# A change to a kernel

A Trainium2 kernel in raw Bass. Each change is traced through the code before it is run; then its result is given, and at the end why.

## The inputs

From the reference program:

~~~python
kernel_name = 'mk_xattn_ffn_d2_seqx_r8_8b9961'
~~~

The reference program's inputs, by name, type and shape:

~~~text
x: float32 [32, 64, 512]
ctx_4096: float32 [32, 64, 512]
mask_1x1xSxS2_ff0: float32 [1, 1, 64, 64]
L0_xattn_Wq_w: float32 [512, 512]
L0_xattn_Wq_b: float32 [512]
L0_xattn_Wk_w: float32 [512, 512]
L0_xattn_Wk_b: float32 [512]
L0_xattn_fn_w: float32 [512]
L0_xattn_qn_w: float32 [512]
L0_xattn_kn_w: float32 [512]
L0_ffn_c1_w: float32 [16, 512]
L0_ffn_c2_w: float32 [1792, 16]
L0_ffn_w1: float32 [1792, 512]
L0_ffn_w2t: float32 [1792, 512]
L1_xattn_Wq: float32 [4096, 512]
L1_xattn_Wk: float32 [1024, 512]
L1_xattn_Wv: float32 [1024, 512]
L1_xattn_Wo: float32 [512, 4096]
L1_xattn_q_norm_w: float32 [128]
L1_xattn_k_norm_w: float32 [128]
L1_ffn_weight: float32 [512, 512]
L1_ffn_bias: float32 [512]
L1_ffn_centroids: float32 [64, 512]
L1_ffn_assignments: int32 [512]
~~~

## The kernel

This version passes the check below. Parts that the changes do not touch are left out, as marked.

~~~python
from contextlib import ExitStack
import numpy as np
import concourse.bass as bass
from concourse import mybir
F32 = mybir.dt.float32
F32R = mybir.dt.float32r
BF16 = mybir.dt.bfloat16
F16 = mybir.dt.float16
I32 = mybir.dt.int32
ALU = mybir.AluOpType
ACT = mybir.ActivationFunctionType
AX = mybir.AxisListType
P = 128
D = 512
KD = D // P
ROWS = 2048
S = 64
CHUNK = 512
TPC = CHUNK // P
NCH = ROWS // CHUNK
NT = ROWS // P
# ... lines 22 to 32 left out
G = H // KVH
NCL = 64
LN_EPS = 1e-5
L0_EPS = 1e-6
# ... lines 37 to 45 left out
LOW_DOWN = 2.0 ** -24
# ... lines 47 to 54 left out
class Prep:
    def __init__(self, nc, ctx, mem):
        self.m = mem
        sem = lambda n: ctx.enter_context(nc.semaphore(n))
# ... lines 59 to 61 left out
    def dve_stats(self, dve, p, cn, tiles=range(TPC)):
        m = self.m
        for t in tiles:
            ins = dve.bn_stats(m.ln_st[:, t, :], m.x[:, bass.ts(cn * TPC + t, D)])
# ... lines 66 to 69 left out
        dve.memset(m.ln_ve[:, :], LN_EPS)
        for t in range(TPC):
            ins = dve.bn_aggr(m.ln_mv[:, t, :], m.ln_st[:, t, :])
        ins.then_inc(self.var, 1)
        dve.wait_ge(self.var, 3 * p + 2)
        dve.tensor_scalar(m.ln_nm[:, :], m.ln_mv[:, :, 0], -1.0, None, ALU.mult)
        dve.tensor_scalar(m.ln_ve[:, :], m.ln_mv[:, :, 1], LN_EPS, ACT_UP ** -2, ALU.add, ALU.mult).then_inc(self.var, 1)
    def pool_rstd(self, pool, p):
        m = self.m
        pool.wait_ge(self.var, 3 * p + 3)
        pool.tensor_tensor(m.ln_rs[:, :], m.ln_ve[:, :], m.neg_half[:, 0:TPC], ALU.pow).then_inc(self.rstd, 1)
        pool.wait_ge(self.rstd, p + 1)
        pool.tensor_tensor(m.ln_sh[:, :], m.ln_nm[:, :], m.ln_rs[:, :], ALU.mult).then_inc(self.shift, 1)
    def dve_norm(self, dve, p, cn):
        m = self.m
        dve.wait_ge(self.rstd, p + 1)
        for t in range(TPC):
            ins = dve.tensor_scalar(m.xln[:, t, :], m.x[:, bass.ts(cn * TPC + t, D)], m.ln_mv[:, t, 0:1],
                                    m.ln_rs[:, t:t + 1], ALU.subtract, ALU.mult)
        ins.then_inc(self.norm, 1)
    def act_norm(self, act, p, cn):
# ... lines 91 to 93 left out
        for t in range(TPC):
            ins = act.activation(m.xln[:, t, :], m.x[:, bass.ts(cn * TPC + t, D)], ACT.Identity, bias=m.ln_sh[:, t:t + 1],
                                 scale=m.ln_rs[:, t:t + 1])
# ... lines 97 to 108 left out
    def dve_lo(self, dve, p, banks, xT_hi, xT_lo, ks=range(KD)):
        for k in ks:
            dve.wait_ge(self.hi, p * KD + k + 1)
            dve.tensor_tensor(xT_lo[:, k, :], banks[k][:, :], xT_hi[:, k, :], ALU.subtract).then_inc(self.lo, 1)
# ... lines 113 to 116 left out
def persistent(nc, ctx):
    m = Mem()
    sb = lambda n, s, d=F32: ctx.enter_context(nc.sbuf_tensor(n, s, d))
    m.x = sb("x_res", [P, NT * D])
# ... lines 121 to 125 left out
    m.neg_half = sb("neg_half", [P, TPC * G])
    m.ln_st, m.ln_mv = sb("ln_st", [P, TPC, 6]), sb("ln_mv", [P, TPC, 2])
    m.ln_ve, m.ln_rs = sb("ln_ve", [P, TPC]), sb("ln_rs", [P, TPC])
    m.ln_nm, m.ln_sh = sb("ln_nm", [P, TPC]), sb("ln_sh", [P, TPC])
# ... lines 130 to 134 left out
    m.bank = [ctx.enter_context(nc.psum_tensor(f"bank{i}", [P, 512], F32)) for i in range(8)]
    return m
def l0_attention(nc, ctx, m, prep, fw, a):
    l0 = Mem()
    sb = lambda n, s, d=F32: ctx.enter_context(nc.sbuf_tensor("a0_" + n, s, d))
    a0_sems = []
    def sem(n):
        a0_sems.append(nc.alloc_semaphore("a0_" + n))
        return a0_sems[-1]
    bq_bank, bk_bank, bxT, b_prep, bqT, bkT, b_s, b_att = m.bank
    b_pT = b_s[:, P:2 * P]
    RING = 4
    w_raw = [m.x[:, (NT - 8 + 4 * n) * D:(NT - 4 + 4 * n) * D].rearrange("p (k f) -> p k f", k=KD)
             for n in range(2)]
    big = sb("big", [P, 4 * KD * D + 2 * KD * CHUNK + 2 * RING * D], F32R)
# ... lines 150 to 152 left out
    f_hi, f_lo = (big[:, 6 * KD * D + h * RING * D:6 * KD * D + (h + 1) * RING * D] for h in range(2))
# ... lines 154 to 160 left out
    xn, cw, kn, qb, kb = (wide[:, n * D:(n + 1) * D] for n in range(5))
    cT_raw = [wide[:, n * D:(n + 1) * D].rearrange("p (k f) -> p k f", k=KD) for n in (5, 6)]
    fnw_T = sb("fnw_T", [P, KD])
    xT_hi, cT_hi, qT_hi, kT_hi = (xT4_hi[:, :, n * P:(n + 1) * P] for n in range(4))
    xT_lo, cT_lo, qT_lo, kT_lo = (xT4_lo[:, :, n * P:(n + 1) * P] for n in range(4))
    qnw = kn
# ... lines 167 to 178 stand in the diff
    x_in, c_in_, cT_in, rows0_in = sem("x_in"), sem("ctx_in"), sem("ctxT_in"), sem("rows0_in")
    wait_x = lambda eng, n: eng.wait_ge(x_in, n * 16) if n else eng.wait_ge(rows0_in, 32)
    wait_c = lambda eng, n: eng.wait_ge(c_in_, n * 16) if n else eng.wait_ge(rows0_in, 32)
    w1_in = [sem("w1_in0"), sem("w1_in1")]
    ident_ok, off_ok, half_ok = sem("ident_steps"), sem("off_ok"), sem("half_ok")
# ... lines 184 to 195 stand in the diff
    s_wmx, s_wmT, s_w1s = sem("w1_max_steps"), sem("w1_max_ps"), sem("w1_scaled")
    c1_raw = fw.c1_raw[:, :, :].rearrange("p k f -> p (k f)")
    MAX_AT = {n: n - 1 for n in range(1, 5)}
    SPLIT_AT = {n: n - 6 for n in range(6, 14)}
    STAT_AT = {5 + t: t for t in range(TPC)}
    ROOT_AT = 9
    NORM_AT = {NT - 6 + t: t for t in range(TPC)}
    PREP_AT = {NT - 5 + t: t for t in range(TPC)}
# ... lines 204 to 207 left out
    x_rows, c_rows = a.x.rearrange("(n p) d -> n p d", p=P), a.ctx.rearrange("(n p) d -> n p d", p=P)
    def run(body, tail=None):
        def go(eng):
            body(0, first=True)
            for n in range(1, NT - 2):
                body(n)
            body(NT - 2, ahead=False)
            body(NT - 1, ahead=False, project=False)
            if tail:
# ... lines 217 to 230 stand in the diff
        sp.dma_start(w_raw[0], a.l0_wq).then_inc(wq_in, 16)
        sp.dma_start(bk, a.l0_bk.partition_broadcast(P)).then_inc(const_in, 16)
# ... lines 233 to 240 stand in the diff
        sp.wait_ge(c_zero, 2)
        for n in range(3):
            sp.dma_start(fw.c1_raw[:, :, 32 * n:32 * n + RANK], a.c1).then_inc(c_in, 16)
            sp.dma_start(fw.c2_raw[32 * n:32 * n + RANK, :], a.c2).then_inc(c_in, 16)
        for n in range(2, NT):
# ... lines 246 to 252 stand in the diff
        pool.wait_ge(ident_ok, 1)
        pool.affine_select(out=m.ident[:, :], in_=m.ident[:, :], compare_op=ALU.not_equal, fill=1.0, base=0,
                           pattern=[[-1, P]], channel_multiplier=1).then_inc(ident_ok, 1)
        pool.memset(m.ones[:, :], 1.0).then_inc(half_ok, 1)
# ... lines 257 to 260 left out
        def weigh(n):
            wait_c(pool, n)
            if n:
                pool.wait_ge(s_fl, n)
# ... lines 265 to 279 stand in the diff
                               ALU.subtract).then_inc(s_fl, 1)
        def features_T(n):
# ... lines 282 to 306 stand in the diff
                split_c1_c2()
        def split_w1(s):
            cols = bass.ts(s, W1P // 2)
# ... lines 310 to 323 stand in the diff
            pool.wait_ge(ch_ok, 2)
            pool.tensor_tensor(fw.c1_lo[:, :, :], fw.c1_raw[:, :, :], fw.c1_hi[:, :, :], ALU.subtract).then_inc(cl_ok, 1)
            pool.wait_ge(cl_ok, 1)
            pool.tensor_tensor(fw.c2st[64:96, :], fw.c2_raw[64:96, :], fw.c2st[64:96, :], ALU.subtract).then_inc(cl_ok, 1)
            pool.wait_ge(cl_ok, 2)
        run(body)(pool)
# ... lines 330 to 335 stand in the diff
                act.wait_ge(s_qss, n - 1)
# ... lines 337 to 343 stand in the diff
                act.wait_ge(s_att, n - RING + 1)
            act.copy(f_hi[:, bass.ts(n % RING, D)], cw[:, :]).then_inc(s_f, 1)
        def rows_T(n):
            act.wait_ge(s_xT, n + 1)
            act.copy(xT_hi[:, :, :], blk(bxT)).then_inc(s_xTh, 1)
        def features_T(n):
            act.wait_ge(cT_in, (n + 1) * 16)
            if n:
                act.wait_ge(s_k, n)
            act.copy(cT_hi[:, :, :], cT_raw[n % 2][:, :, :]).then_inc(s_cTh, 1)
        def key_squares(n):
            act.wait_ge(s_kb, n + 1)
# ... lines 356 to 366 stand in the diff
            act.copy(qT_hi[:, :, :], blk(bqT)).then_inc(s_qTh, 1)
            act.wait_ge(s_kT, n + 1)
            act.copy(kT_hi[:, :, :], blk(bkT)).then_inc(s_kTh, 1)
        def load_w1(n, p):
            if n < 6:
                act.wait_ge(s_wmx, n - 1)
# ... lines 373 to 384 stand in the diff
            t = NORM_AT[n]
            act.wait_ge(prep.shift, 1)
            act.activation(m.xln[:, t, :], m.x[:, bass.ts(t, D)], ACT.Identity, bias=m.ln_sh[:, t:t + 1],
                           scale=m.ln_rs[:, t:t + 1]).then_inc(prep.norm if t == TPC - 1 else s_n0, 1)
        def body(n, first=False, ahead=True, project=True):
            if ahead:
                squares_c(n + 2)
# ... lines 392 to 404 stand in the diff
                rows_T(n + 2)
            if project:
                qk_T(n + 1)
# ... lines 408 to 413 stand in the diff
                act.copy(m.xT_hi[:, :, t * P:(t + 1) * P], blk(b_prep)).then_inc(prep.hi, 1)
            if n in LOAD_AT:
                load_w1(n, LOAD_AT[n])
            if n in SPLIT_AT:
                split_w1(SPLIT_AT[n])
            if n in NORM_AT:
                first_rows(n)
            if project and not ahead:
# ... lines 422 to 425 left out
        act.dma_start(m.x[:, 0:D], x_rows[0]).then_inc(rows0_in, 16)
        act.dma_start(craw[:, 0:D], c_rows[0]).then_inc(rows0_in, 16)
        act.dma_start(fnw, a.l0_fnw.partition_broadcast(P)).then_inc(fnw_in, 16)
        features_T(0)
        act.wait_ge(fnwT_in, 16)
        for k in range(KD):
            act.wait_ge(wk_in[k // 2], 16)
            act.activation(w_hi[1][:, k, :], w_raw[1][:, k, :], ACT.Copy, scale=fnw_T[:, k:k + 1]).then_inc(wh_ok, 1)
        normalise(0)
        squares_c(0)
        rows_T(0)
        act.wait_ge(wq_in, 16)
        for k in range(KD):
# ... lines 439 to 466 stand in the diff
        def key_bias(n):
# ... lines 468 to 482 stand in the diff
        def qk_T(n):
            dve.wait_ge(s_qTh, n + 1)
            dve.tensor_tensor(qT_lo[:, :, :], blk(bqT), qT_hi[:, :, :], ALU.subtract)
            dve.wait_ge(s_kTh, n + 1)
            dve.tensor_tensor(kT_lo[:, :, :], blk(bkT), kT_hi[:, :, :], ALU.subtract).then_inc(s_kTl, 1)
        def attended(n):
            dve.wait_ge(s_att, n + 1)
            dve.wait_ge(s_rden, n + 1)
# ... lines 491 to 511 stand in the diff
                attended(n - 1)
                dve.wait_ge(s_x, n)
            dve.wait_ge(s_p, n + 1)
            dve.reciprocal(rden[:, :], den[:, :]).then_inc(s_rden, 1)
            if project:
                qk_T(n + 1)
            dve.wait_ge(s_pTh, n + 1)
            dve.scalar_tensor_tensor(pT_lo[:, :], b_pT, crs(n), pT_hi[:, :], ALU.mult, ALU.subtract).then_inc(s_pTl, 1)
            if n in STAT_AT:
                prep.dve_stats(dve, 0, 0, [STAT_AT[n]])
            if n in PREP_AT:
# ... lines 523 to 525 left out
                dve.tensor_tensor(m.xT_lo[:, :, cols], blk(b_prep), m.xT_hi[:, :, cols], ALU.subtract)\
# ... lines 527 to 561 left out
        dve.memset(off[S:P, S:P], 0.0).then_inc(off_ok, 1)
        statistics(0)
        for k in range(KD):
# ... lines 565 to 589 stand in the diff
            for k in range(KD):
                ins = pe.transpose(bxT[:, k * P:(k + 1) * P], xn[:, k * P:(k + 1) * P], m.ident[:, :])
            ins.then_inc(s_xT, 1)
        def project_k(n, first=False):
# ... lines 594 to 600 left out
        def project_q(n, first=False):
# ... lines 602 to 608 left out
        def q_T(n):
            pe.wait_ge(s_qb, n + 1)
# ... lines 611 to 613 left out
        def k_T(n):
            pe.wait_ge(s_kn, n + 1)
# ... lines 616 to 618 left out
        def attend(n):
            pe.wait_ge(s_pTl, n + 1)
            pe.wait_ge(s_fl, n + 1)
            pe.wait_ge(s_rden, n + 1)
            row = bass.ts(n % RING, D)
            split_mm(pe, b_att[:, :], pT_hi[:, :], pT_lo[:, :], f_hi[:, row], f_lo[:, row], True, True).then_inc(s_att, 1)
        def body(n, first=False, ahead=True, project=True):
            if project:
# ... lines 627 to 642 left out
            if project:
# ... lines 644 to 653 left out
            if n == NT - 1:
# ... lines 655 to 664 left out
        project_k(0, first=True)
        rows_T(0)
        project_q(0, first=True)
        pe.wait_ge(s_kb, 1)
# ... lines 669 to 675 left out
        run(body, last)(pe)
    l0.sp, l0.pool, l0.act, l0.dve, l0.pe = sp_steps, pool_steps, act_steps, dve_steps, pe_steps
    l0.sems, l0.big, l0.wide = a0_sems, big, wide
    l0.s_q, l0.s_s, l0.s_att, l0.s_x, l0.s_xTl, l0.s_qb, l0.s_kb = s_q, s_s, s_att, s_x, s_xTl, s_qb, s_kb
    l0.s_kTl, l0.s_pTl, l0.s_cw, l0.s_kn, l0.s_qss, l0.w1l_ok, l0.cl_ok = s_kTl, s_pTl, s_cw, s_kn, s_qss, w1l_ok, cl_ok
    return l0
# ... lines 682 to 692 left out
def stage_l0_attention_sparse_ffn(nc, m, prep, fw, r, a):
    with ExitStack() as ctx:
        l0 = l0_attention(nc, ctx, m, prep, fw, a)
        sb = lambda n, s, d=F32: ctx.enter_context(nc.sbuf_tensor("f0_" + n, s, d))
        sem = lambda n: ctx.enter_context(nc.semaphore("f0_" + n))
        bank = m.bank
        i_banks, h_banks, hT_banks, o_banks = bank[0:2], bank[2:4], bank[4:6], bank[6:8]
        low_bank, first_low = bank[7], bank[3]
# ... lines 701 to 704 left out
        w2_hi, w2_lo = l0.big[:, 0:NI * D], l0.big[:, NI * D:2 * NI * D]
# ... lines 706 to 710 left out
        low = sb("low", [RK3, CHUNK], F32R)
        marks = l0.wide[:, 2 * D:2 * D + 2 * QC].bitcast(BF16)
        eq = [marks[:, n * QC:(n + 1) * QC] for n in range(2)]
        rank = [marks[:, (2 + n) * QC:(3 + n) * QC] for n in range(2)]
        small = l0.wide[:, D:D + 128]
# ... lines 716 to 718 left out
        hT_hi, hT_lo = (l0.big[:, 2 * NI * D + e * 2 * CHUNK:2 * NI * D + (e + 1) * 2 * CHUNK]
# ... lines 720 to 723 left out
        s_low, s_lowh, s_lowl = sem("low_ps"), sem("low_hi_ok"), sem("low_ok")
# ... lines 725 to 731 left out
        def _(sp):
            l0.sp(sp)
            sp.wait_ge(l0.w1l_ok, 8)
# ... lines 735 to 741 left out
            for s_read in (l0.s_qb, l0.s_kb, l0.s_kn, l0.s_cw, l0.s_qss):
                sp.wait_ge(s_read, NT)
# ... lines 744 to 750 left out
        def _(pool):
            l0.pool(pool)
# ... lines 753 to 761 left out
            def split_w2(n):
                cols = slice(n * PW, (n + 1) * PW)
                pool.wait_ge(wh_ok, n + 1)
                pool.tensor_tensor(w2_lo[:, cols], raw[n], w2_hi[:, cols], ALU.subtract).then_inc(wl_ok, 1)
            w2_pieces = {(0, 1): [0], (0, 2): [1], (0, 3): [2], (1, 0): [3], (1, 1): [4], (1, 2): [5], (1, 3): [6]}
            def chunk(c, first=False):
                if first:
                    pool.wait_ge(l0.s_att, NT)
                for t in range(TPC):
# ... lines 771 to 775 left out
                    if t == TPC - 3:
                        prep.pool_rstd(pool, c + 1)
# ... lines 778 to 781 left out
        def _(act):
            l0.act(act)
            def low_hi(c, from_bank):
                act.wait_ge(s_low, c + 1)
                act.activation(low[:, :], from_bank[0:RK3, :], ACT.Copy, scale=LOW_DOWN).then_inc(s_lowh, 1)
# ... lines 787 to 796 left out
            def chunk(c, first=False):
                low_hi(c, first_low if first else low_bank)
                if first:
                    act.wait_ge(l0.s_q, NT)
# ... lines 801 to 810 left out
            for g in range(NQ):
                hidden_hi(NT - 1, g)
        @block.vector
        def _(dve):
# ... lines 815 to 836 left out
            def hidden_lo(n, g):
                w = TG[g].stop - TG[g].start
                dve.wait_ge(s_hTh, n * NQ + g + 1)
                dve.tensor_tensor(hT_lo[:, slot(g), :], hT_banks[g % 2][:, 0:w * P].rearrange("p (j s) -> p j s", s=P),
                                  hT_hi[:, slot(g), :], ALU.subtract).then_inc(s_hTl, 1)
            def add_out(n, odd):
# ... lines 843 to 856 stand in the diff
                        find_max(n, q)
                        if before:
                            hidden_lo(n - 1, q)
# ... lines 860 to 864 left out
                    if before:
# ... lines 866 to 873 left out
            for g in range(NQ):
                hidden_lo(NT - 1, g)
# ... lines 876 to 884 left out
            add_out(NT - 1, 1)
        @block.tensor
        def _(pe):
# ... lines 888 to 907 left out
            def block_scores(c, t, n, q, before, first):
                cols = slice(q * QC, (q + 1) * QC)
                if t == 0 and q == 0:
                    pe.wait_ge(s_lowl, c + 1)
                if before or q >= 2:
                    pe.wait_ge(s_eq, n * NQ + q - 1)
                pe.matmul(i_banks[q % 2][:, 0:QC], low[:, t * P:(t + 1) * P], c2st[:, cols], start=True, stop=True).then_inc(s_i, 1)
            def hidden(n, q, t, before):
                rows, cols = slice(t * P, (t + 1) * P), slice(q * QC, (q + 1) * QC)
                if before or q >= 2:
                    pe.wait_ge(s_hm, n * NQ + q - 1)
                elif q == 1:
                    pe.wait_ge(s_lowl, 1)
# ... lines 921 to 929 left out
            def chunk(c, first=False):
                if not first:
                    low_rank(low_bank)
                for t in range(TPC):
                    n, before = c * TPC + t, not (first and t == 0)
                    late_low = t == 0
                    old = dict(odd=(t + 1) % 2, free=not (first and t < 3), split=first and t == 1)
                    for q in range(NQ):
                        if before:
# ... lines 939 to 945 stand in the diff
                            out_rows(n - 1, q - 1, **old)
                    if t == TPC - 1:
                        pe.wait_ge(s_eq, (n + 1) * NQ)
                        pe.wait_ge(s_hTl, n * NQ)
                        prep.pe_transpose(pe, c + 1, prep_banks)
                    if before:
# ... lines 952 to 954 left out
            def while_softmax(pe, part):
                if part == 0:
                    prep.wait_ready(pe, 0)
                    pe.wait_ge(l0.cl_ok, 1)
                    low_rank(first_low)
# ... lines 960 to 969 stand in the diff
            for g in range(NQ):
                hidden_T(NT - 1, g)
                if g >= 1:
                    out_rows(NT - 1, g - 1, 1)
            out_rows(NT - 1, NQ - 1, 1)
        return l0.sems
def stage_l1_attention_gated_ffn(nc, m, prep, r, a, done_sems):
    p0 = NCH
    with ExitStack() as ctx:
        sb = lambda n, s, d=F32: ctx.enter_context(nc.sbuf_tensor("a1_" + n, s, d))
        sem = lambda n: ctx.enter_context(nc.semaphore("a1_" + n))
# ... lines 981 to 1001 left out
        kss, kve, krs = sb("kss", [P, TPC]), sb("kve", [P, TPC]), sb("krs", [P, TPC])
        qss, qve, qrs = sb("qss", [P, TPC * G]), sb("qve", [P, TPC * G]), sb("qrs", [P, TPC * G])
# ... lines 1004 to 1016 left out
        s_kv, s_kvact, s_vl, s_kve, s_krs, s_kn = (sem("kv_ps"), sem("kv_act"), sem("v_ok"), sem("kve_ok"),
                                                   sem("krs_ok"), sem("kn_ok"))
        s_kT, s_kTh, s_kTl = sem("kT_ps"), sem("kT_hi_ok"), sem("kT_ok")
        s_q, s_qact, s_ql, s_qss, s_qve, s_qrs = (sem("q_ps"), sem("q_act"), sem("q_ok"), sem("qss_ps"),
                                                  sem("qve_ok"), sem("qrs_ok"))
# ... lines 1022 to 1041 left out
        bias, col_sel = craw[0][:, 0, :], craw[0][:, 1, :]
# ... lines 1043 to 1048 left out
        gnm, gnm10, gden, grden = gsb("nmx", [P, NT]), gsb("nmx10", [P, NT]), gsb("den", [P, NT]), gsb("rden", [P, NT])
        row_sel, row_gain, hit_any = gsb("row_sel", [P, NT]), gsb("row_gain", [P, NT]), gsb("hit_any", [P, NCL])
# ... lines 1051 to 1065 left out
        dense_tile = lambda n: (n // TPC, bass.ts(n % TPC, P), dense_banks[n % len(dense_banks)])
# ... lines 1067 to 1075 left out
        def run(eng, body):
            for c in range(NCH):
                body(c, 0, fresh=c < NCH - 1)
            with eng.Fori(1, KVH - 1) as g:
                for c in range(NCH):
                    body(c, g)
            for c in range(NCH):
                body(c, KVH - 1, ahead=False, more=c < NCH - 1)
        @block.sync
        def _(sp):
# ... lines 1086 to 1099 left out
            sp.dma_start(bias, a.l1_b.partition_broadcast(P)).then_inc(const_in, 16)
# ... lines 1101 to 1112 left out
            for n in range(NT):
                sp.wait_ge(s_out, n + 1)
                sp.dma_start(out_tiles[n], m.x[:, bass.ts(n, D)]).then_inc(out_in, 16)
            sp.wait_ge(out_in, 16 * NT)
        @block.gpsimd
        def _(pool):
            def add_mask(i, u):
                pool.wait_ge(s_sc, i * 2 + u + 1)
                pool.tensor_tensor(blocks(prob[u][:, :]), blocks(prob[u][:, :]),
                                   mask[:, :].unsqueeze(1).broadcast_to([P, NB, S]), ALU.add).then_inc(s_mk, 1)
            def normalise(i, u):
                pool.wait_ge(s_rden, i * 2 + u + 1)
                pool.tensor_tensor(blocks(prob[u][:, :]), blocks(prob[u][:, :]),
                                   rden[:, u * NB:(u + 1) * NB].unsqueeze(2).broadcast_to([P, NB, S]),
                                   ALU.mult).then_inc(s_p, 1)
            def roots(n):
                pool.wait_ge(s_kve, n + 1)
                pool.tensor_tensor(krs[:, :], kve[:, :], m.neg_half[:, 0:TPC], ALU.pow).then_inc(s_krs, 1)
                pool.wait_ge(s_qve, n + 1)
                pool.tensor_tensor(qrs[:, :], qve[:, :], m.neg_half[:, :], ALU.pow).then_inc(s_qrs, 1)
            def body(c, g, fresh=False, ahead=True, more=True):
# ... lines 1134 to 1136 left out
                if fresh and c < NCH - 2:
                    prep.pool_rstd(pool, p0 + c + 2)
                if not ahead and c >= 1:
                    prep.pool_rstd(pool, pf + c - 1)
                normalise(i, 0)
                normalise(i, 1)
                if more:
                    roots(i + 1)
            prep.pool_rstd(pool, p0 + 1)
            roots(0)
# ... lines 1147 to 1149 left out
            run(pool, body)
            prep.pool_rstd(pool, pf + NCH - 1)
            for n in range(NT):
                xt = m.x[:, bass.ts(n, D)]
                pool.wait_ge(s_t, n + 1)
                pool.wait_ge(s_b, n + 1)
                pool.tensor_tensor(xt, xt, gated[n % TPC], ALU.add).then_inc(s_out, 1)
        @block.scalar
        def _(act):
            def split_q(n):
                act.wait_ge(s_ws, n * 5 + 5)
                act.activation(wq_hi[:, :, :], q_raw, ACT.Copy, scale=wscale[:, 0:1]).then_inc(wqh_ok, 1)
            def split_kv(n):
                act.wait_ge(s_kv, n * NCH * 2)
                for h in range(2):
                    cols = slice(h * HD, (h + 1) * HD)
                    ins = act.activation(wkv_hi[:, :, cols], kv_raw[:, :, cols], ACT.Copy, scale=wscale[:, 1 + h:2 + h])
                ins.then_inc(wkvh_ok, 1)
            def split_o(n):
                act.wait_ge(s_x, n * NCH * TPC + 1)
                act.activation(wo_hi[:, :, :], o_raw, ACT.Copy, scale=wscale[:, 3:4]).then_inc(woh_ok, 1)
            def split_ctx(c):
                act.wait_ge(s_cs, c * 5)
                act.activation(cT_hi[c][:, :, :], craw[c % 2][:, :, :], ACT.Copy, scale=cscale[:, c:c + 1]).then_inc(s_cTh, 1)
            def query(n, j):
                act.wait_ge(s_q, n * G + j + 1)
                act.activation(part(qT_hi, j), blocks(q_banks[j][:, :]), ACT.Copy, scale=SUM_DOWN)
                act.activation(part(q2, j), blocks(q_banks[j][:, :]), ACT.Square, scale=SUM_DOWN).then_inc(s_qact, 1)
            def keys_values(n, b, e):
                act.wait_ge(s_kv, n * 2 + b + 1)
                kv = kv_banks[b][:, :].rearrange("p (t w) -> p t w", t=2)
                act.activation(v_hi[e][:, 2 * b:2 * b + 2, :], kv[:, :, HD:], ACT.Copy, scale=KV_DOWN)
                for u in range(2):
                    ins = act.activation(kn[:, 2 * b + u, :], kv[:, u, 0:HD], ACT.Square, scale=KV_DOWN,
                                         accum_out=kss[:, 2 * b + u:2 * b + u + 1])
                ins.then_inc(s_kvact, 1)
            def keys_T(n):
                act.wait_ge(s_kT, n + 1)
                act.activation(kT_hi[:, :], kT_bank[:, :], ACT.Copy, scale=wqk[:, :]).then_inc(s_kTh, 1)
            def exps(i, u):
                act.wait_ge(s_nm, i * 2 + u + 1)
                for b in range(NB):
                    pt, col = prob[u][:, b * S:(b + 1) * S], u * NB + b
                    ins = act.activation(pt, pt, ACT.Exp, bias=nmx[:, col:col + 1], accum_out=den[:, col:col + 1])
                ins.then_inc(s_e, 1)
            def probs_T(i, u):
                act.wait_ge(s_pT, i * 2 + u + 1)
                act.activation(pT_hi[u][:, :], pT_banks[u][:, :], ACT.Copy, scale=PROB_UP).then_inc(s_pTh, 1)
            def gated_exps(c):
# ... lines 1199 to 1201 left out
                for t in range(TPC):
                    col = slice(c * TPC + t, c * TPC + t + 1)
                    ins = act.activation(ex[c % 2][:, t, :], logits_of(c)[:, t, :], ACT.Exp, scale=logit_inv[:, :],
                                         bias=gnm10[:, col], accum_out=gden[:, col])
                ins.then_inc(s_ge, 1)
            def split_gated():
                act.wait_ge(s_gm, 7)
                act.activation(gw_hi, gw_raw[:, :, :], ACT.Copy, scale=gscale[:, 0:1]).then_inc(gwh_ok, 1)
                act.activation(cent_hi, cent_raw, ACT.Copy, scale=gscale[:, 1:2]).then_inc(gwh_ok, 1)
            def outputs(i, u):
                act.wait_ge(s_pv, i * 2 + u + 1)
                for b in range(2):
                    ins = act.activation(oT_hi[:, u * NB:(u + 1) * NB, b * S:(b + 1) * S], blocks(pv_banks[u][b][:, :]),
                                         ACT.Copy, scale=OUT_DOWN)
                ins.then_inc(s_oTh, 1)
            def body(c, g, fresh=False, ahead=True, more=True):
# ... lines 1218 to 1264 left out
            for k in range(KD):
                act.activation(wq_hi[:, k, :], q_raw[:, k, :], ACT.Copy, scale=wscale[:, 0:1]).then_inc(wqh_ok, 1)
            split_kv(0)
            act.activation(cT_hi[0][:, :, :], craw[0][:, :, :], ACT.Copy, scale=wscale[:, 4:5]).then_inc(s_cTh, 1)
# ... lines 1269 to 1275 left out
            run(act, body)
# ... lines 1277 to 1280 left out
        def _(dve):
# ... lines 1282 to 1326 left out
            def chunk_factors(c, scale, inv):
# ... lines 1328 to 1330 left out
                dve.tensor_scalar(ceps[:, col], scale, scale, L1_EPS * KV_DOWN ** 2, ALU.mult, ALU.mult).then_inc(s_ce, 1)
# ... lines 1332 to 1336 left out
            def split_ctx(c):
                dve.wait_ge(s_cTh, c + 1)
                dve.scalar_tensor_tensor(cT_lo[c][:, :, :], craw[c % 2][:, :, :], cscale[:, c:c + 1], cT_hi[c][:, :, :],
                                         ALU.mult, ALU.subtract).then_inc(s_cTl, 1)
            def split_q(n):
                dve.wait_ge(wqh_ok, n + KD)
                dve.scalar_tensor_tensor(wq_lo[:, :, :], q_raw, wscale[:, 0:1], wq_hi[:, :, :], ALU.mult,
                                         ALU.subtract).then_inc(wql_ok, 1)
# ... lines 1345 to 1351 left out
            def split_o(n):
                dve.wait_ge(woh_ok, n + 1)
                dve.scalar_tensor_tensor(wo_lo[:, :, :], o_raw, wscale[:, 3:4], wo_hi[:, :, :], ALU.mult,
                                         ALU.subtract).then_inc(wol_ok, 1)
            def add_out(c, i, t):
                dve.wait_ge(s_o, i * TPC + t + 1)
                xt = m.x[:, bass.ts(c * TPC + t, D)]
                dve.scalar_tensor_tensor(xt, o_banks[t % 2][:, :], oinv[:, c:c + 1], xt, ALU.mult, ALU.add).then_inc(s_x, 1)
            def query(n, j):
                dve.wait_ge(s_qact, n * G + j + 1)
                dve.scalar_tensor_tensor(part(qT_lo, j), blocks(q_banks[j][:, :]), SUM_DOWN, part(qT_hi, j),
                                         ALU.mult, ALU.subtract).then_inc(s_ql, 1)
            def query_sums(n, tiles=range(TPC)):
                for t in tiles:
                    dve.wait_ge(s_qss, n * TPC + t + 1)
# ... lines 1367 to 1372 left out
                dve.tensor_scalar(qve[:, :], qss[:, :], qeps[:, :], qgain[:, :], ALU.add, ALU.mult).then_inc(s_qve, 1)
            def values(n, b, e):
                dve.wait_ge(s_kvact, n * 2 + b + 1)
                kv = kv_banks[b][:, :].rearrange("p (t w) -> p t w", t=2)
                dve.scalar_tensor_tensor(v_lo[e][:, 2 * b:2 * b + 2, :], kv[:, :, HD:], KV_DOWN, v_hi[e][:, 2 * b:2 * b + 2, :],
                                         ALU.mult, ALU.subtract).then_inc(s_vl, 1)
            def key_squares(c, n):
                dve.tensor_scalar(kve[:, :], kss[:, :], 1.0 / HD, keps[:, c:c + 1], ALU.mult, ALU.add).then_inc(s_kve, 1)
            def keys(n):
                dve.wait_ge(s_krs, n + 1)
# ... lines 1383 to 1385 left out
                ins.then_inc(s_kn, 1)
            def keys_T(n):
                dve.wait_ge(s_kTh, n + 1)
                dve.scalar_tensor_tensor(kT_lo[:, :], kT_bank[:, :], wqk[:, :], kT_hi[:, :],
                                         ALU.mult, ALU.subtract).then_inc(s_kTl, 1)
# ... lines 1391 to 1402 left out
            def probs_T(i, u):
                dve.wait_ge(s_pTh, i * 2 + u + 1)
                dve.scalar_tensor_tensor(pT_lo[u][:, :], pT_banks[u][:, :], PROB_UP, pT_hi[u][:, :],
                                         ALU.mult, ALU.subtract).then_inc(s_pTl, 1)
# ... lines 1407 to 1437 left out
            def gated_split():
                dve.wait_ge(gwh_ok, 1)
                dve.scalar_tensor_tensor(gw_lo, gw_raw[:, :, :], gscale[:, 0:1], gw_hi, ALU.mult, ALU.subtract).then_inc(gwl_ok, 1)
                dve.wait_ge(gwh_ok, 2)
                dve.scalar_tensor_tensor(cent_lo, cent_raw, gscale[:, 1:2], cent_hi, ALU.mult, ALU.subtract).then_inc(gwl_ok, 1)
# ... lines 1443 to 1472 left out
            def gated_rows(n):
                _, _, dn = dense_tile(n)
                xt = m.x[:, bass.ts(n, D)]
# ... lines 1476 to 1480 left out
                dve.scalar_tensor_tensor(xt, bias, row_sel[:, n:n + 1], xt, ALU.mult, ALU.add).then_inc(s_b, 1)
            def body(c, g, fresh=False, ahead=True, more=True):
                i = g * NCH + c
                prepare = fresh and c < NCH - 2
                dve.wait_ge(s_qrs, i + 1)
# ... lines 1486 to 1596 left out
            for k in range(KD):
                dve.wait_ge(wqh_ok, k + 1)
                dve.scalar_tensor_tensor(wq_lo[:, k, :], q_raw[:, k, :], wscale[:, 0:1], wq_hi[:, k, :], ALU.mult,
                                         ALU.subtract).then_inc(wql_ok if k == KD - 1 else wq0_ok, 1)
# ... lines 1601 to 1608 left out
            dve.scalar_tensor_tensor(cT_lo[0][:, :, :], craw[0][:, :, :], wscale[:, 4:5], cT_hi[0][:, :, :], ALU.mult,
                                     ALU.subtract).then_inc(s_cTl, 1)
# ... lines 1611 to 1634 left out
            dve.tensor_tensor(bias, bias, col_sel, ALU.mult).then_inc(s_colsel, 1)
# ... lines 1636 to 1639 left out
        def _(pe):
# ... lines 1641 to 1675 left out
            def query_squares_T(n, t, first=False):
# ... lines 1677 to 1682 left out
                ins.then_inc(s_qss, 1)
            def keys_T(n):
                pe.wait_ge(s_kn, n + 1)
# ... lines 1686 to 1688 left out
            def scores(i, u):
                if u == 0:
                    pe.wait_ge(s_kTl, i + 1)
                    pe.wait_ge(s_ql, (i + 1) * G)
                    pe.wait_ge(s_qve, i + 1)
# ... lines 1694 to 1745 left out
            def body(c, g, fresh=False, ahead=True, more=True):
# ... lines 1747 to 1839 left out
        prep = Prep(nc, ctx, m)
# ... lines 1841 to 1900 left out
~~~

## The check

Each version is built for the chip and then run in the instruction-level simulator with its race detector on. The run must end, and the outputs must be finite and agree with the reference within bounds. A version can fail by a data race, a semaphore race, a deadlock, NaN or inf, wrong values, a read of memory that it has not written, or a refusal by the build. The simulator fills memory that was never written with NaN and refuses most reads of bytes that still belong to an earlier tile.

## Change 1, to the kernel above

~~~diff
--- before.py
+++ after.py
@@ -167,12 +167,11 @@
     sq = m.shared[:, SHARED - D:SHARED]
     prob = sb("prob", [P, P])
     pT_hi, pT_lo = sb("pT_hi", [P, P], F32R), sb("pT_lo", [P, P], F32R)
-    st, mv, ve, rs = sb("ln_st", [P, 6]), sb("ln_mv", [P, 2]), sb("ln_ve", [P, 1]), sb("ln_rs", [P, 1])
-    nm, sh = sb("ln_nm", [P, 1]), sb("ln_sh", [P, 1])
-    css, cve, crs4 = sb("css", [P, 1]), sb("cve", [P, 1]), sb("crs", [P, RING])
+    st, mv2, rs2, sh2 = sb("ln_st", [P, 6]), sb("ln_mv", [P, 2, 2]), sb("ln_rs", [P, 2]), sb("ln_sh", [P, 2])
+    rs, sh = (lambda n: rs2[:, n % 2:n % 2 + 1]), (lambda n: sh2[:, n % 2:n % 2 + 1])
+    css, crs4 = sb("css", [P, 1]), sb("crs", [P, RING])
     crs = lambda n: crs4[:, n % RING:n % RING + 1]
-    kss, kve, krs = sb("kss", [P, 1]), sb("kve", [P, 1]), sb("krs", [P, 1])
-    qss, qve, qrs = sb("qss", [P, 1]), sb("qve", [P, 1]), sb("qrs", [P, 1])
+    kss, krs, qss, qrs = (sb(n, [P, 1]) for n in ("kss", "krs", "qss", "qrs"))
     nmx, den, rden = sb("nmx", [P, 1]), sb("den", [P, 1]), sb("rden", [P, 1])
     const_in, fnw_in, fnwT_in, wq_in = sem("const_in"), sem("fnw_in"), sem("fnwT_in"), sem("wq_in")
     wk_in = [sem(f"wk{k}_in") for k in range(2)]
@@ -184,12 +183,10 @@
     c_zero, c_in, ch_ok, cl_ok = sem("c_zero"), sem("c_in"), sem("c_hi_ok"), sem("c_ok")
     wh_ok, wl_ok, wqk_ok, w1h_ok, w1l_ok = sem("w_hi_ok"), sem("w_lo_ok"), sem("wqk_ok"), sem("w1_hi_ok"), sem("w1_ok")
     s_ve, s_rs, s_sh, s_xn = sem("ln_var_steps"), sem("ln_rs_ok"), sem("ln_shift_ok"), sem("xn_ok")
-    s_css, s_cve, s_crs, s_cw, s_f, s_fl = (sem("css_ok"), sem("cve_ok"), sem("crs_ok"), sem("cw_ok"), sem("f_ok"),
-                                            sem("f_lo_ok"))
+    s_css, s_crs, s_cw, s_f, s_fl = sem("css_ok"), sem("crs_ok"), sem("cw_ok"), sem("f_ok"), sem("f_lo_ok")
     s_xT, s_xTh, s_xTl, s_cTh, s_cTl = sem("xT_ps"), sem("xT_hi_ok"), sem("xT_ok"), sem("cT_hi_ok"), sem("cT_ok")
     s_q, s_k, s_qb, s_kb = sem("q_ps"), sem("k_ps"), sem("qb_ok"), sem("kb_ok")
-    s_kss, s_kve, s_krs, s_kn, s_qss, s_qve, s_qrs = (sem("kss_ok"), sem("kve_ok"), sem("krs_ok"), sem("kn_ok"),
-                                                      sem("qss_ok"), sem("qve_ok"), sem("qrs_ok"))
+    s_kss, s_krs, s_kn, s_qss, s_qrs = sem("kss_ok"), sem("krs_ok"), sem("kn_ok"), sem("qss_ok"), sem("qrs_ok")
     s_qT, s_kT, s_qTh, s_kTh, s_kTl = sem("qT_ps"), sem("kT_ps"), sem("qT_hi_ok"), sem("kT_hi_ok"), sem("qkT_ok")
     s_s, s_nmx, s_p, s_rden = sem("s_ps"), sem("scores_max_steps"), sem("prob_ok"), sem("rden_ok")
     s_pT, s_pTh, s_pTl, s_att, s_x = sem("pT_ps"), sem("pT_hi_ok"), sem("pT_ok"), sem("att_ps"), sem("x_ok")
@@ -217,14 +214,16 @@
                 tail(NT - 1)
         return go
     def sp_steps(sp):
-        def load(n):
+        def load_x(n):
+            if n > 1:
+                sp.wait_ge(x_in, (n - 1) * 16)
+            sp.dma_start(m.x[:, bass.ts(n, D)], x_rows[n]).then_inc(x_in, 16)
+        def load_c(n):
             sp.wait_ge(cT_in, n * 16)
             if n > 1:
-                sp.wait_ge(x_in, (n - 1) * 16)
                 sp.wait_ge(c_in_, (n - 1) * 16)
-            sp.dma_start(m.x[:, bass.ts(n, D)], x_rows[n]).then_inc(x_in, 16)
+            sp.dma_start(cT_raw[n % 2][:, :, :], a.l0_ctxT[n]).then_inc(cT_in, 16)
             sp.dma_start(craw[:, bass.ts(n % 2, D)], c_rows[n]).then_inc(c_in_, 16)
-            sp.dma_start(cT_raw[n % 2][:, :, :], a.l0_ctxT[n]).then_inc(cT_in, 16)
         sp.dma_start(cT_raw[0][:, :, :], a.l0_ctxT[0]).then_inc(cT_in, 16)
         for k in range(2):
             sp.dma_start(w_raw[1][:, 2 * k:2 * k + 2, :], a.l0_wk[:, 2 * k:2 * k + 2, :]).then_inc(wk_in[k], 16)
@@ -233,8 +232,10 @@
         sp.dma_start(bq, a.l0_bq.partition_broadcast(P)).then_inc(const_in, 16)
         sp.dma_start(qnw[:, :], a.l0_qnw.partition_broadcast(P)).then_inc(const_in, 16)
         sp.dma_start(wqk, a.l0_knw.partition_broadcast(P)).then_inc(const_in, 16)
-        load(1)
+        load_c(1)
+        load_x(1)
         sp.wait_ge(const_in, 64)
+        load_x(2)
         for n in range(2):
             sp.dma_start(w1_raw[n], a.w1[:, n * W1P:(n + 1) * W1P]).then_inc(w1_in[n], 16)
         sp.wait_ge(wl_ok, 2 * KD)
@@ -246,7 +247,9 @@
             sp.wait_ge(s_css, n - 1)
             sp.wait_ge(s_cw, n - 1)
             sp.wait_ge(s_cTl, n - 1)
-            load(n)
+            load_c(n)
+            if n + 1 < NT:
+                load_x(n + 1)
     def pool_steps(pool):
         pool.memset(m.ident[:, :], 0.0).then_inc(ident_ok, 1)
         pool.memset(m.neg_half[:, :], -0.5).then_inc(half_ok, 1)
@@ -265,15 +268,18 @@
             else:
                 pool.wait_ge(fnw_in, 16)
             pool.tensor_tensor(cw[:, :], craw[:, bass.ts(n % 2, D)], fnw, ALU.mult).then_inc(s_cw, 1)
-        def roots(n):
-            pool.wait_ge(s_ve, n * 3 + 3)
-            pool.tensor_tensor(rs[:, :], ve[:, :], m.neg_half[:, 0:1], ALU.pow).then_inc(s_rs, 1)
+        def row_root(n):
+            pool.wait_ge(s_ve, n * 2 + 2)
+            if n >= 2:
+                pool.wait_ge(s_xn, n - 1)
+            pool.tensor_scalar(rs(n), mv2[:, n % 2, 1:2], LN_EPS, -0.5, ALU.add, ALU.pow).then_inc(s_rs, 1)
             pool.wait_ge(s_rs, n + 1)
-            pool.tensor_tensor(sh[:, :], nm[:, :], rs[:, :], ALU.mult).then_inc(s_sh, 1)
-            pool.wait_ge(s_cve, n + 1)
+            pool.tensor_scalar(sh(n), mv2[:, n % 2, 0:1], -1.0, rs(n), ALU.mult, ALU.mult).then_inc(s_sh, 1)
+        def features_root(n):
+            pool.wait_ge(s_css, n + 1)
             if n >= RING:
                 pool.wait_ge(s_pTl, n - RING + 1)
-            pool.tensor_tensor(crs(n), cve[:, :], m.neg_half[:, 0:1], ALU.pow).then_inc(s_crs, 1)
+            pool.tensor_scalar(crs(n), css[:, :], D * L0_EPS, -0.5, ALU.add, ALU.pow).then_inc(s_crs, 1)
         def features_lo(n):
             pool.wait_ge(s_f, n + 1)
             pool.tensor_tensor(f_lo[:, bass.ts(n % RING, D)], cw[:, :], f_hi[:, bass.ts(n % RING, D)],
@@ -282,25 +288,31 @@
             pool.wait_ge(s_cTh, n + 1)
             pool.tensor_tensor(cT_lo[:, :, :], cT_raw[n % 2][:, :, :], cT_hi[:, :, :], ALU.subtract).then_inc(s_cTl, 1)
         def key_root(n):
-            pool.wait_ge(s_kve, n + 1)
-            pool.tensor_tensor(krs[:, :], kve[:, :], m.neg_half[:, 0:1], ALU.pow).then_inc(s_krs, 1)
+            pool.wait_ge(s_kss, n + 1)
+            if n:
+                pool.wait_ge(s_kn, n)
+            pool.tensor_scalar(krs[:, :], kss[:, :], D * L0_EPS, -0.5, ALU.add, ALU.pow).then_inc(s_krs, 1)
         def query_root(n):
-            pool.wait_ge(s_qve, n + 1)
-            pool.tensor_tensor(qrs[:, :], qve[:, :], m.neg_half[:, 0:1], ALU.pow).then_inc(s_qrs, 1)
+            pool.wait_ge(s_qss, n + 1)
+            if n:
+                pool.wait_ge(s_nmx, 2 * n - 1)
+            pool.tensor_scalar(qrs[:, :], qss[:, :], D * L0_EPS, -0.5, ALU.add, ALU.pow).then_inc(s_qrs, 1)
         def body(n, first=False, ahead=True, project=True):
+            query_root(n)
             if ahead:
-                roots(n + 2)
+                features_root(n + 2)
+            if n + 3 < NT:
+                row_root(n + 3)
+            if n == ROOT_AT:
+                prep.pool_rstd(pool, 0)
             if project:
                 key_root(n + 1)
+                pool.wait_ge(s_kn, n + 2)
             if ahead:
+                features_T(n + 2)
                 features_lo(n + 2)
-                features_T(n + 2)
-            if project:
-                query_root(n + 1)
             if n < NT - 3:
                 weigh(n + 3)
-            if n == ROOT_AT:
-                prep.pool_rstd(pool, 0)
             if n - 1 in SPLIT_AT:
                 split_w1(SPLIT_AT[n - 1])
             if project and not ahead:
@@ -310,14 +322,16 @@
             pool.wait_ge(w1h_ok, s + 1)
             pool.tensor_tensor(fw.w1_lo[:, cols], w1_piece(s), fw.w1_hi[:, cols], ALU.subtract).then_inc(w1l_ok, 1)
         features_T(0)
-        roots(0)
+        row_root(0)
+        features_root(0)
         weigh(0)
+        key_root(0)
+        row_root(1)
         features_T(1)
-        key_root(0)
-        roots(1)
-        query_root(0)
         features_lo(0)
+        features_root(1)
         weigh(1)
+        row_root(2)
         features_lo(1)
         weigh(2)
         def split_c1_c2():
@@ -330,6 +344,8 @@
     def act_steps(act):
         def squares_c(n):
             wait_c(act, n)
+            if n:
+                act.wait_ge(s_crs, n)
             if n == 1:
                 act.wait_ge(s_kss, 1)
             elif n >= 2:
@@ -337,7 +353,9 @@
             act.activation(sq, craw[:, bass.ts(n % 2, D)], ACT.Square, accum_out=css[:, :]).then_inc(s_css, 1)
         def normalise(n):
             act.wait_ge(s_sh, n + 1)
-            act.activation(xn[:, :], m.x[:, bass.ts(n, D)], ACT.Identity, bias=sh[:, :], scale=rs[:, :]).then_inc(s_xn, 1)
+            if n:
+                act.wait_ge(s_xT, n)
+            act.activation(xn[:, :], m.x[:, bass.ts(n, D)], ACT.Identity, bias=sh(n), scale=rs(n)).then_inc(s_xn, 1)
         def features(n):
             act.wait_ge(s_cw, n + 1)
             if n >= RING:
@@ -356,11 +374,14 @@
             act.wait_ge(s_css, min(n + 2, NT) if n else 1)
             if n:
                 act.wait_ge(s_qss, n)
+                act.wait_ge(s_krs, n)
             act.activation(sq, kb[:, :], ACT.Square, accum_out=kss[:, :]).then_inc(s_kss, 1)
         def query_squares(n):
             act.wait_ge(s_qb, n + 1)
             act.wait_ge(s_kss, n + 1)
             act.wait_ge(s_css, min(n + 2, NT))
+            if n:
+                act.wait_ge(s_qrs, n)
             act.activation(sq, qb[:, :], ACT.Square, accum_out=qss[:, :]).then_inc(s_qss, 1)
         def qk_T(n):
             act.wait_ge(s_qT, n + 1)
@@ -373,12 +394,13 @@
             else:
                 act.wait_ge(w1l_ok, 2 * p - 2)
             act.dma_start(w1_raw[p % 2], a.w1[:, p * W1P:(p + 1) * W1P]).then_inc(w1_in[p % 2], 16)
-        def split_w1(s):
+        def scale_w1(s):
             p = s // 2
             if s == 0:
                 act.wait_ge(s_wmx, 13)
             act.wait_ge(w1_in[p % 2], 16 * (p // 2 + 3))
             act.activation(w1_piece(s), w1_piece(s), ACT.Copy, scale=w1_scale[:, 0:1]).then_inc(s_w1s, 1)
+        def split_w1(s):
             act.wait_ge(s_w1s, s + 1)
             act.copy(fw.w1_hi[:, bass.ts(s, W1P // 2)], w1_piece(s)).then_inc(w1h_ok, 1)
         def first_rows(n):
@@ -392,13 +414,13 @@
                 normalise(n + 2)
             elif project:
                 act.activation(c1_raw, c1_raw, ACT.Copy, scale=w1_scale[:, 1:2]).then_inc(s_w1s, 1)
-            if project:
-                key_squares(n + 1)
             if ahead:
                 features(n + 2)
                 features_T(n + 2)
             if project:
-                query_squares(n + 1)
+                key_squares(n + 1)
+            if n in SPLIT_AT:
+                scale_w1(SPLIT_AT[n])
             act.wait_ge(s_nmx, n * 2 + 2)
             act.activation(prob[:, :], prob[:, :], ACT.Exp, bias=nmx[:, :], accum_out=den[:, :]).then_inc(s_p, 1)
             if ahead:
@@ -408,6 +430,8 @@
             act.wait_ge(s_pT, n + 1)
             act.wait_ge(s_crs, n + 1)
             act.activation(pT_hi[:, :], b_pT, ACT.Copy, scale=crs(n)).then_inc(s_pTh, 1)
+            if project:
+                query_squares(n + 1)
             if n in PREP_AT:
                 t = PREP_AT[n]
                 act.wait_ge(prep.ps, t + 1)
@@ -439,28 +463,22 @@
             act.copy(w_hi[0][:, k, :], w_raw[0][:, k, :]).then_inc(wh_ok, 1)
         features_T(1)
         key_squares(0)
+        normalise(1)
         squares_c(1)
-        normalise(1)
-        query_squares(0)
         rows_T(1)
         features(0)
         qk_T(0)
+        query_squares(0)
         features(1)
         run(body)(act)
-    def dve_steps(dve):
+    def dve_steps(dve, before_last):
         def statistics(n):
-            xt = m.x[:, bass.ts(n, D)]
             wait_x(dve, n)
-            dve.bn_stats(st[:, :], xt).then_inc(s_ve, 1)
-            dve.wait_ge(s_ve, n * 3 + 1)
-            dve.memset(ve[:, :], LN_EPS)
-            dve.bn_aggr(mv[:, :], st[:, :]).then_inc(s_ve, 1)
-            dve.wait_ge(s_ve, n * 3 + 2)
-            dve.tensor_scalar(nm[:, :], mv[:, 0:1], -1.0, None, ALU.mult)
-            dve.tensor_scalar(ve[:, :], mv[:, 1:2], LN_EPS, None, ALU.add).then_inc(s_ve, 1)
-        def features_mean(n):
-            dve.wait_ge(s_css, n + 1)
-            dve.tensor_scalar(cve[:, :], css[:, :], 1.0 / D, L0_EPS, ALU.mult, ALU.add).then_inc(s_cve, 1)
+            dve.bn_stats(st[:, :], m.x[:, bass.ts(n, D)]).then_inc(s_ve, 1)
+            dve.wait_ge(s_ve, n * 2 + 1)
+            if n >= 2:
+                dve.wait_ge(s_sh, n - 1)
+            dve.bn_aggr(mv2[:, n % 2, :], st[:, :]).then_inc(s_ve, 1)
         def rows_T(n):
             dve.wait_ge(s_xTh, n + 1)
             dve.tensor_tensor(xT_lo[:, :, :], blk(bxT), xT_hi[:, :, :], ALU.subtract).then_inc(s_xTl, 1)
@@ -468,15 +486,9 @@
             dve.wait_ge(s_k, n + 1)
             dve.wait_ge(s_crs, n + 1)
             dve.scalar_tensor_tensor(kb[:, :], bk_bank[:, :], crs(n), bk, ALU.mult, ALU.add).then_inc(s_kb, 1)
-        def key_mean(n):
-            dve.wait_ge(s_kss, n + 1)
-            dve.tensor_scalar(kve[:, :], kss[:, :], D * L0_EPS, None, ALU.add).then_inc(s_kve, 1)
         def query_bias(n):
             dve.wait_ge(s_q, n + 1)
             dve.tensor_tensor(qb[:, :], bq_bank[:, :], bq, ALU.add).then_inc(s_qb, 1)
-        def query_mean(n):
-            dve.wait_ge(s_qss, n + 1)
-            dve.tensor_scalar(qve[:, :], qss[:, :], D * L0_EPS, None, ALU.add).then_inc(s_qve, 1)
         def scale_keys(n):
             dve.wait_ge(s_krs, n + 1)
             dve.scalar_tensor_tensor(kn[:, :], kb[:, :], krs[:, :], wqk, ALU.mult, ALU.mult).then_inc(s_kn, 1)
@@ -491,21 +503,18 @@
             xt = m.x[:, bass.ts(n, D)]
             dve.scalar_tensor_tensor(xt, b_att[:, :], rden[:, :], xt, ALU.mult, ALU.add).then_inc(s_x, 1)
         def body(n, first=False, ahead=True, project=True):
-            if ahead:
-                statistics(n + 2)
-                features_mean(n + 2)
             if project:
                 key_bias(n + 1)
-                key_mean(n + 1)
+            if n + 3 < NT:
+                statistics(n + 3)
+            if project:
+                scale_keys(n + 1)
                 query_bias(n + 1)
-                scale_keys(n + 1)
             dve.wait_ge(s_s, n + 1)
             dve.wait_ge(s_qrs, n + 1)
             dve.scalar_tensor_tensor(prob[:, :], b_s[:, 0:P], qrs[:, :], off[:, :], ALU.mult, ALU.add).then_inc(s_nmx, 1)
             dve.wait_ge(s_nmx, n * 2 + 1)
             dve.tensor_reduce(nmx[:, :], prob[:, :], AX.X, ALU.max, negate=True).then_inc(s_nmx, 1)
-            if project:
-                query_mean(n + 1)
             if ahead:
                 rows_T(n + 2)
             if not first:
@@ -565,25 +574,24 @@
             dve.wait_ge(wh_ok, k + 1)
             dve.scalar_tensor_tensor(w_lo[1][:, k, :], w_raw[1][:, k, :], fnw_T[:, k:k + 1], w_hi[1][:, k, :],
                                      ALU.mult, ALU.subtract).then_inc(wl_ok, 1)
-        features_mean(0)
         rows_T(0)
         for k in range(KD):
             dve.wait_ge(wh_ok, KD + k + 1)
             dve.tensor_tensor(w_lo[0][:, k, :], w_raw[0][:, k, :], w_hi[0][:, k, :], ALU.subtract).then_inc(wl_ok, 1)
         dve.wait_ge(const_in, 64)
         key_bias(0)
-        key_mean(0)
+        statistics(1)
         dve.scalar_tensor_tensor(wqk, qnw[:, :], float(D) ** 0.5, wqk, ALU.mult, ALU.mult).then_inc(wqk_ok, 1)
         dve.wait_ge(wqk_ok, 1)
-        query_bias(0)
         dve.wait_ge(off_ok, 2)
         scale_keys(0)
-        statistics(1)
-        features_mean(1)
-        query_mean(0)
+        query_bias(0)
         rows_T(1)
+        statistics(2)
         qk_T(0)
-        run(body, attended)(dve)
+        run(body)(dve)
+        before_last()
+        attended(NT - 1)
     def pe_steps(pe, filler):
         def rows_T(n):
             pe.wait_ge(s_xn, n + 1)
@@ -843,14 +851,17 @@
                 dve.wait_ge(s_og, (n + 1) * NQ)
                 xt = m.x[:, bass.ts(n, D)]
                 dve.scalar_tensor_tensor(xt, o_banks[odd][:, :], fw.w1_out[:, :], xt, ALU.mult, ALU.add).then_inc(s_x, 1)
-            l0.dve(dve)
+            def low_lo(c, from_bank):
+                dve.wait_ge(s_lowh, c + 1)
+                dve.scalar_tensor_tensor(low[32:64, :], from_bank[32:64, :], LOW_DOWN, low[32:64, :], ALU.mult,
+                                         ALU.subtract).then_inc(s_lowl, 1)
+            l0.dve(dve, lambda: low_lo(0, first_low))
             def chunk(c, first=False):
                 if first:
                     dve.wait_ge(l0.s_x, NT)
                     dve.wait_ge(l0.cl_ok, 2)
-                dve.wait_ge(s_lowh, c + 1)
-                dve.scalar_tensor_tensor(low[32:64, :], (first_low if first else low_bank)[32:64, :], LOW_DOWN, low[32:64, :], ALU.mult,
-                                         ALU.subtract).then_inc(s_lowl, 1)
+                else:
+                    low_lo(c, low_bank)
                 for t in range(TPC):
                     n, before = c * TPC + t, not (first and t == 0)
                     for q in range(NQ):
@@ -939,7 +950,8 @@
                             hidden_T(n - 1, q)
                         for what in ("hi" if late_low and q == 0 else "ih"):
                             if what == "i":
-                                block_scores(c, t, n, q, before, first)
+                                if not (first and t == 0 and q < 2):
+                                    block_scores(c, t, n, q, before, first)
                             elif not (first and t == 0 and q == 0):
                                 hidden(n, q, t, before)
                         if before and q >= 1:
@@ -960,10 +972,12 @@
                 else:
                     pe.wait_ge(l0.w1l_ok, 8)
                     hidden(0, 0, 0, False)
+                    pe.wait_ge(l0.cl_ok, 2)
+                    pe.wait_ge(l0.s_qb, NT)
+                    pe.wait_ge(l0.s_kb, NT)
+                    block_scores(0, 0, 0, 0, False, True)
+                    block_scores(0, 0, 0, 1, False, True)
             l0.pe(pe, while_softmax)
-            pe.wait_ge(l0.cl_ok, 2)
-            pe.wait_ge(l0.s_qb, NT)
-            pe.wait_ge(l0.s_kb, NT)
             chunk(0, first=True)
             with pe.Fori(1, NCH) as c:
                 chunk(c)
~~~

### Trace

1. The diff, hunk by hunk.
   - Tiles: `st`, `mv2` [P,2,2], `rs2`, `sh2` with parity views `rs(n)`, `sh(n)`. `ve`, `nm`, `cve`, `kve`, `qve` go.
   - Semaphores `s_cve`, `s_kve`, `s_qve` go.
   - SP: `load` becomes `load_x` and `load_c`, with x one row block further ahead.
   - Pool: `row_root`, `features_root`, `key_root`, `query_root` use `tensor_scalar` with add and pow. The body and prologue are reordered.
   - ACT: waits on `s_crs`, `s_xT`, `s_krs`, `s_qrs` are added. `scale_w1` is split from `split_w1`, and `query_squares` moves after `pT_hi`.
   - DVE: `statistics` takes two steps of `s_ve`, the order changes, and `before_last` is added.
   - FFN: `low_lo(0)` is issued before the last `attended`. PE issues block scores 0 and 1 inside `while_softmax`.

2. Are the factors numerically the same? Old `cve = css/D + L0_EPS`, so `crs = (css/D+eps)^-0.5`. New `crs = (css + D*eps)^-0.5`, which is smaller by sqrt(D) = 22.6. The key and query roots already used `D * L0_EPS` with no 1/D, and `wqk` carries sqrt(D). For `crs`, the consumers are `key_bias` (`bk_bank*crs + bk`), `pT_hi` scale and `pT_lo`. None of these changes in the diff. A compensation would need a sqrt(D) elsewhere.

3. Where could it sit? `sq` is written by `ACT.Square, accum_out=css` in `squares_c` with no scale shown, unchanged. Weights: `w_hi[1] = w_raw[1]*fnw_T` on ACT and `w_lo[1]` likewise on DVE; `cw = craw*fnw` on Pool. If `fnw` and `fnw_T` arrived pre-multiplied by sqrt(D), the old form with 1/D would be wrong, and the old form passes. The DMAs of `fnw` stand in the printed lines as `a.l0_fnw.partition_broadcast(P)`, unchanged, and the diff touches no host code. The bias `bk` is added unscaled.

4. Does something cancel the factor? In `key_bias`, kb = craw_n·W·crs + bk. It is then normalised by its own root, so a uniform factor would cancel only with bk = 0 and negligible eps. The value path uses `crs` in `pT_hi` directly: att = sum(p·crs·f), and x gains att·rden, with `rden` = 1/den from the unscaled exponentials. So the attended sum is smaller by 22.6. Nothing after it normalises this away; it is added to x as a residual in `attended`.

5. Could the old version hold a second factor? Its `cve` used 1.0/D with L0_EPS, which is mean square plus eps, the plain RMS form, and crs = cve^-0.5 was consumed as is. Features with unit fnw have RMS 1. The new crs makes RMS 1/22.6. The question is whether this reaches the outputs: layer 0 attention output enters x, and its size is that of an average of unit-RMS rows, which is comparable with x unless the softmax is very flat. The off-block mask is S = 64 wide, so the average is at least about 1/8 in RMS. A loss of 95% of it stands far above a split-precision kernel's error. It also feeds a cluster or maximum choice downstream (`find_max`, `eq`), which amplifies it.

6. Deadlock in the prologues? Pool: features_T(0), row_root(0) waits `s_ve` 2 (statistics(0) is first on DVE), features_root(0) waits `s_css` 1. ACT: normalise(0), squares_c(0), rows_T(0), w_hi[0], features_T(1) needing `s_k` 1, key_squares(0) needing `s_kb` 1. DVE reaches key_bias(0) after the w_lo work. Pool key_root(0) waits `s_kss` 1, then row_root(1) waits `s_ve` 4 from statistics(1), issued after key_bias(0). DVE scale_keys(0) needs `s_krs` 1, already possible. ACT normalise(1) needs `s_sh` 2 and `s_xT` 1, squares_c(1) needs `s_crs` 1. Pool features_T(1) needs `s_cTh` 2, issued before. features_lo(0) needs `s_f` 1: ACT features(0) follows rows_T(1), which needs `s_xT` 2 from normalise(1). These are met. ACT qk_T(0) needs the PE transposes, then query_squares(0) follows; Pool's query_root(0) is in body(0), after the prologue's features_lo(1). ACT features(1) needs `s_cw` 2 from weigh(1), which Pool issues after features_root(1) needing `s_css` 2. No cycle.

7. Steady body n: Pool query_root(n) waits `s_qss` n+1, issued by ACT at the end of body n-1, and `s_nmx` 2n-1, the scalar read of body n-1. ACT body n: squares_c(n+2) needs `s_crs` n+2; Pool gave it in body n-1. normalise(n+2) needs `s_sh` n+3, from row_root(n+2) in body n-1. key_squares(n+1) waits `s_css` n+3, issued at the start of the body. Pool features_root(n+2) follows. DVE statistics(n+3) needs x_in of n+3; SP's loop at m loads x(m+1), with `s_css` m-1 = n+1 for m = n+2. Closed. At n = 13 statistics(16) is skipped.

8. Buffers: `mv2` slot n%2 is rewritten after `s_sh` n-1, so row n-2 has been read. `rs(n)` is rewritten after `s_xn` n-1. `st` at n is rewritten after the previous aggr with no new wait; it is the same queue. The x region: w_raw occupies blocks 8 to 15, while load_x(2) touches block 2; load_x(9) comes at m = 8, after the `wl_ok` wait. Likely closed.

9. PE early block scores: they read low and c2st after `cl_ok` 2, and bank[0:2] after `s_qb`/`s_kb` NT. `s_lowl` 1 comes from DVE `low_lo` before `attended(15)`. `low_lo` waits on ACT `low_hi` after l0.act, which needs only PE's part 0. No cycle.

10. Weighing: synchronisation likely holds on the printed lines. The factor of sqrt(512) in `crs` is certain on every schedule and finite. Its only possible rescue is a scale in left-out lines, and those are unchanged and agreed with the old 1/D form. The outputs are forecast to be finite and outside the bounds.

Verdict before the run: it gives wrong values (chance of passing: 7 in 100).

### Result

The version was refused by the build.

~~~text
AssertionError: tensor_scalar on nc.gpsimd: op0=add and op1=pow must each be one of bypass, add, subtract, mult, max, min, is_equal, is_gt, is_ge, is_le, is_lt, the Pool engine's TENSOR_SCALAR op set (neuron-cc: NCC_IXCG966 "Instruction engine check failed (Pool)"; a bit-vector op pair is a Vector-engine-only form there, NCC_IBIR766). not_equal and the bit-vector ops run on nc.vector.tensor_scalar; divide, pow, mod and abs_max on neither engine's tensor_scalar
  line 758, in stage_l0_attention_sparse_ffn: @block.gpsimd
  line 760, in _: l0.pool(pool)
  line 325, in pool_steps: row_root(0)
  line 275, in row_root: pool.tensor_scalar(rs(n), mv2[:, n % 2, 1:2], LN_EPS, -0.5, ALU.add, ALU.pow).then_inc(s_rs, 1)
~~~

## Why change 1 failed

Another version passed the same check. Against the failing version (the hunks that bear on the fault; one other is left out):

~~~diff
--- before.py
+++ after.py
@@ -187,6 +187,7 @@
     s_xT, s_xTh, s_xTl, s_cTh, s_cTl = sem("xT_ps"), sem("xT_hi_ok"), sem("xT_ok"), sem("cT_hi_ok"), sem("cT_ok")
     s_q, s_k, s_qb, s_kb = sem("q_ps"), sem("k_ps"), sem("qb_ok"), sem("kb_ok")
     s_kss, s_krs, s_kn, s_qss, s_qrs = sem("kss_ok"), sem("krs_ok"), sem("kn_ok"), sem("qss_ok"), sem("qrs_ok")
+    s_rve = sem("root_input")
     s_qT, s_kT, s_qTh, s_kTh, s_kTl = sem("qT_ps"), sem("kT_ps"), sem("qT_hi_ok"), sem("kT_hi_ok"), sem("qkT_ok")
     s_s, s_nmx, s_p, s_rden = sem("s_ps"), sem("scores_max_steps"), sem("prob_ok"), sem("rden_ok")
     s_pT, s_pTh, s_pTl, s_att, s_x = sem("pT_ps"), sem("pT_hi_ok"), sem("pT_ok"), sem("att_ps"), sem("x_ok")
@@ -268,18 +269,23 @@
             else:
                 pool.wait_ge(fnw_in, 16)
             pool.tensor_tensor(cw[:, :], craw[:, bass.ts(n % 2, D)], fnw, ALU.mult).then_inc(s_cw, 1)
+        roots = iter(range(1, 4 * NT + 1))
+        def root(out, mean, down, eps, done):
+            pool.tensor_scalar(out, mean, down, eps, ALU.mult, ALU.add).then_inc(s_rve, 1)
+            pool.wait_ge(s_rve, next(roots))
+            pool.tensor_tensor(out, out, m.neg_half[:, 0:1], ALU.pow).then_inc(done, 1)
         def row_root(n):
             pool.wait_ge(s_ve, n * 2 + 2)
             if n >= 2:
                 pool.wait_ge(s_xn, n - 1)
-            pool.tensor_scalar(rs(n), mv2[:, n % 2, 1:2], LN_EPS, -0.5, ALU.add, ALU.pow).then_inc(s_rs, 1)
+            root(rs(n), mv2[:, n % 2, 1:2], 1.0, LN_EPS, s_rs)
             pool.wait_ge(s_rs, n + 1)
             pool.tensor_scalar(sh(n), mv2[:, n % 2, 0:1], -1.0, rs(n), ALU.mult, ALU.mult).then_inc(s_sh, 1)
         def features_root(n):
             pool.wait_ge(s_css, n + 1)
             if n >= RING:
                 pool.wait_ge(s_pTl, n - RING + 1)
-            pool.tensor_scalar(crs(n), css[:, :], D * L0_EPS, -0.5, ALU.add, ALU.pow).then_inc(s_crs, 1)
+            root(crs(n), css[:, :], 1.0 / D, L0_EPS, s_crs)
         def features_lo(n):
             pool.wait_ge(s_f, n + 1)
             pool.tensor_tensor(f_lo[:, bass.ts(n % RING, D)], cw[:, :], f_hi[:, bass.ts(n % RING, D)],
@@ -291,12 +297,12 @@
             pool.wait_ge(s_kss, n + 1)
             if n:
                 pool.wait_ge(s_kn, n)
-            pool.tensor_scalar(krs[:, :], kss[:, :], D * L0_EPS, -0.5, ALU.add, ALU.pow).then_inc(s_krs, 1)
+            root(krs[:, :], kss[:, :], 1.0, D * L0_EPS, s_krs)
         def query_root(n):
             pool.wait_ge(s_qss, n + 1)
             if n:
                 pool.wait_ge(s_nmx, 2 * n - 1)
-            pool.tensor_scalar(qrs[:, :], qss[:, :], D * L0_EPS, -0.5, ALU.add, ALU.pow).then_inc(s_qrs, 1)
+            root(qrs[:, :], qss[:, :], 1.0, D * L0_EPS, s_qrs)
         def body(n, first=False, ahead=True, project=True):
             query_root(n)
             if ahead:
~~~

The message states the rule: both ops of a Pool `tensor_scalar` must come from a set (bypass, add, subtract, mult, max, min and five comparisons) that leaves out pow, and it says neither engine's `tensor_scalar` takes pow. Change 1 folded the epsilon add and the root into one instruction: `pool.tensor_scalar(rs(n), mv2[:, n % 2, 1:2], LN_EPS, -0.5, ALU.add, ALU.pow)`. While the Pool program is emitted, the prologue calls `features_T(0)` and then `row_root(0)`, and the assertion fires there. `features_root`, `key_root` and `query_root` use the same pair, so they break the same rule once reached. The `sh(n)` line uses mult and mult, both in the set.

The passing kernel was protected because the add ran as `dve.tensor_scalar` and the root as `pool.tensor_tensor(..., m.neg_half[:, 0:1], ALU.pow)`.

The repair's `root` helper cures the refusal. It issues a Pool `tensor_scalar` with mult and add, waits on the new `s_rve`, and then issues `pool.tensor_tensor(out, out, m.neg_half[:, 0:1], ALU.pow)`. All four callers are rewritten to use it. With four roots for each of NT = 16 rows, `s_rve` reaches 64, which matches `range(1, 4 * NT + 1)`.

On a chip. The build refuses this version, so no program exists and nothing reaches a chip.

The trace in hindsight. No step tested operand legality. Step 1 noted that the roots "use `tensor_scalar` with add and pow", and step 2 went straight to their values, assuming the op pair would build. In the printed code every earlier Pool root, `prep.pool_rstd` included, is a `tensor_tensor` against `neg_half`. No `tensor_scalar` there has pow, so the new form was unproven.

Steps 2 to 5 found a second slip that the arithmetic supports: `features_root` dropped the 1/D. The passing version does not have it, since it uses `1.0 / D, L0_EPS`. Its effect on the outputs is not run, and it could not come before a refusal.

Step 8 closed the rewrite of `st` on queue order alone. In the old `statistics`, the wait `dve.wait_ge(s_ve, n * 3 + 2)` made the queue wait for `bn_aggr` to complete, and Change 1 removed it with the third `s_ve` step. Whether the detector would report its absence is not run. Step 8 also named `load_x(9)` at m = 8, but the first load into the `w_raw` blocks is `load_x(8)` at m = 7, still after the `wl_ok` wait.

To carry over. When a change fuses two instructions into one two-op `tensor_scalar`, or moves one to Pool, check each op against what that engine's instruction accepts before its values or its ordering. A pow that the code only ever issues as `tensor_tensor` is a warning.
